# A change to a kernel

A Trainium2 kernel in raw Bass. Each change is traced through the code before it is run; then its result is given, and at the end why.

## The inputs

From the reference program:

~~~python
kernel_name = 'mk_decoder_postln_d1_seqx_r8_9e42a9'
~~~

The reference program's inputs, by name, type and shape:

~~~text
x: float32 [8, 128, 512]
ctx_4096: float32 [8, 128, 512]
L0_attn_scales_q: float32 [4, 4096]
L0_attn_scales_k: float32 [4, 1024]
L0_attn_scales_v: float32 [4, 1024]
L0_attn_scales_o: float32 [32, 512]
L0_attn_qw_q: int32 [512, 4096]
L0_attn_qw_k: int32 [512, 1024]
L0_attn_qw_v: int32 [512, 1024]
L0_attn_qw_o: int32 [4096, 512]
L0_xattn_Wq: float32 [512, 512]
L0_xattn_bq: float32 [512]
L0_xattn_Wk: float32 [512, 512]
L0_xattn_bk: float32 [512]
L0_xattn_Wv: float32 [512, 512]
L0_xattn_bv: float32 [512]
L0_ffn_weight: float32 [512, 512]
L0_ffn_lora_A: float32 [8, 512, 16]
L0_ffn_lora_B: float32 [8, 16, 512]
L0_ffn_gw1: float32 [32, 512]
L0_ffn_gb1: float32 [32]
L0_ffn_ln_gamma: float32 [32]
L0_ffn_ln_beta: float32 [32]
L0_ffn_gw2: float32 [8, 32]
L0_ffn_gb2: float32 [8]
~~~

## The kernel

This version passes the check below. Parts that the changes do not touch are left out, as marked.

~~~python
from contextlib import ExitStack
import numpy as np
import concourse.bass as bass
from concourse import mybir
F32 = mybir.dt.float32
F32R = mybir.dt.float32r
BF16 = mybir.dt.bfloat16
I32 = mybir.dt.int32
U32 = mybir.dt.uint32
ALU = mybir.AluOpType
ACT = mybir.ActivationFunctionType
AX = mybir.AxisListType
P = 128
NB = 8
T = NB * P
D = 512
KC = D // P
NKV = 8
QPK = 4
NT = 2 + QPK
HALF = T // 2
LOW = P // 2
SC = 2 * (P + LOW)
BPH = NB // 2
ZERO = 8.0
SCALE = 1.0 / float(np.sqrt(P))
NEG = -3.0e38
XH = 16
XD = D // XH
XSCALE = 1.0 / float(np.sqrt(XD))
E = 8
R = 16
ER = E * R
GH = 4 * E
CAPACITY = float(int(3.0 * T / E))
ALPHA = 1.0 / R
EPS = 1e-5
# ... lines 38 to 44 stand in the diff
POOL_WEIGHTS = [0, 1, 2]
ACT_WEIGHTS = [3, 4, 5]
ARENA = 32768
HEADS_AT = 20480
OUTS = QPK * KC
RING = 3
LAST = 2 * NKV - 1
PRODUCTS = (
    "G0 G1 G2 G3 G4 G5 G6 G7 G8 O0 G9 O1 G10 G11 G12 G13 O2 O3 G14 G15 G16 O4 O5 G17 O6 G18 G19 O7 G20 O8 G21 "
    "O9 G22 G23 O10 O11 O12 O13 O14 O15").split()
FIRST_TILES = [0, 2, 3, 4, 5, 1]
FIRST_SUMS = "0.1 0.2 2.1 0.3 2.2 3.1 2.3 3.2 4.1 3.3 4.2 5.1 4.3 5.2 1.1 5.3 1.2 1.3".split()
TURNS = "V T0 T1 W0 T2 T3 W1".split()
def wait(eng, sem, value):
    if isinstance(value, int) and value <= 0:
        return
    eng.wait_ge(sem, value)
def build(nc, t, out):
    with ExitStack() as ctx:
        def sb(name, shape, dt=F32):
            return ctx.enter_context(nc.sbuf_tensor(name, shape, dt))
        def sem(name):
            return ctx.enter_context(nc.semaphore(name))
        with ExitStack() as first:
            x_hi = first.enter_context(nc.sbuf_tensor("x_hi", [P, KC, T], F32R))
            x_lo = first.enter_context(nc.sbuf_tensor("x_lo", [P, KC, T], F32R))
        late = sb("late", [P, 2 * KC * T])
        with ExitStack() as first:
            w_sb = first.enter_context(nc.sbuf_tensor("w_sb", [P, NT, KC, P], F32R))
        w_area = sb("w_area", [P, NT * KC * P])
        y = sb("y", [P, NB, D])
        consts = sb("consts", [P, 2 * P + 8 * P])
        ident = consts[:, 0:P]
        ident_b = sb("ident_b", [P, P], BF16)
        mask_b = sb("mask_b", [P, 7 * LOW], BF16)
        small = sb("small", [P, 512])
        scales = sb("scales", [P, NKV * NT * KC])
        out_scales = sb("out_scales", [P, NKV * OUTS])
        wo_sb = sb("wo_sb", [P, QPK, D], F32R)
        minus_ident = sb("minus_ident", [P, P], F32R)
        with ExitStack() as first:
            first.enter_context(nc.sbuf_tensor("before_heads", [P, HEADS_AT], F32))
            heads_hi = first.enter_context(nc.sbuf_tensor("heads_hi", [P, 2, QPK, HALF], F32R))
            heads_lo = first.enter_context(nc.sbuf_tensor("heads_lo", [P, 2, QPK, HALF], F32R))
        arena = sb("arena", [P, ARENA])
        at = [0]
        def carve(*shape, base=None):
            n = int(np.prod(shape))
            if base is not None:
                at[0] = base
            a = at[0]
            at[0] += n
            assert at[0] <= ARENA, at[0]
            v = arena[:, a:a + n]
            if len(shape) == 2:
                return v.rearrange("p (a b) -> p a b", b=shape[1])
            if len(shape) == 3:
                return v.rearrange("p (a b c) -> p a b c", b=shape[1], c=shape[2])
            return v
        w_int = carve(NT * KC * P).bitcast(I32).rearrange("p (c g n) -> p c g n", c=NT, g=KC)
        wo_int = carve(QPK * D).bitcast(I32).rearrange("p (h n) -> p h n", h=QPK)
        q_t = carve(QPK, T)
        q_blocks = q_t.rearrange("p a b -> p (a b)").rearrange("p (b l h m q) -> p b l h m q", b=NB, l=2, h=2, m=2)
        k_t = carve(T)
        v_sb = carve(NB, P)
        raw = carve(RING, HALF)
        turned = carve(2, HALF)
        raw_cos = carve(2, HALF)
        probs = carve(2, 2 * SC)
        probs_t = carve(2 * SC)
        out_part = carve(2, HALF)
        assert at[0] <= HEADS_AT - KC * HALF, at[0]
        k2_halves = [carve(KC, HALF, base=HEADS_AT - KC * HALF), late[:, 3072:3072 + KC * HALF].rearrange("p (a b) -> p a b", b=HALF)]
        def scale_of(j, c, g):
            return scales[:, bass.ds((NT * KC) * j + (KC * c + g), 1)]
        def out_scale_of(j, u):
            return out_scales[:, bass.ds(OUTS * j + u, 1)]
        def y_of(half, nt):
            return y[:, half * BPH:(half + 1) * BPH, nt * P:(nt + 1) * P]
        mask = consts[:, P:2 * P]
# ... lines 125 to 134 left out
        def score_part(i):
            return slice(P * i, P * i + P) if i < 2 else slice(2 * P + LOW * (i - 2), 2 * P + LOW * (i - 1))
# ... lines 137 to 145 left out
        def low_tokens(b):
            start = P * b + LOW * (b % 2)
            return slice(start, start + LOW)
# ... lines 149 to 159 left out
        xs = carve(NB, XH * P, base=0)
# ... lines 161 to 167 left out
        x_max = late[:, 0:XH * P]
# ... lines 169 to 221 left out
        ps = ctx.enter_context(nc.psum_tensor("ps", [P, 8, 512], F32))
# ... lines 223 to 292 left out
        scored2 = sem("scored2")
        scores2_copied = sem("scores2_copied")
        scores2_copied_too = sem("scores2_copied_too")
# ... lines 296 to 329 left out
        def wait_weights(eng, j, c):
            if j == 0:
                wait(eng, w_ready, place(0, c) + 1)
            elif c in ACT_WEIGHTS:
                wait(eng, act_w_ready, len(ACT_WEIGHTS) * (j - 1) + ACT_WEIGHTS.index(c) + 1)
            else:
                wait(eng, w_ready, NT + len(POOL_WEIGHTS) * (j - 1) + POOL_WEIGHTS.index(c) + 1)
        def wait_all_weights(eng, j):
            wait(eng, w_ready, NT + len(POOL_WEIGHTS) * j)
            wait(eng, act_w_ready, len(ACT_WEIGHTS) * j)
# ... lines 340 to 343 left out
        def wait_out_read(eng, p, u):
            if out_by_act(u):
                wait(eng, out_scaled, KC * p + u // KC + 1)
            else:
                wait(eng, out_added, DVE_TILES * QPK * p + dve_index(u) + 1)
        def scaled_count(p, c, g):
            if p == 0:
                return FIRST_SUMS.index(f"{c}.{g}") + 1
            return (GROUPS - NT) * p + (KC - 1) * c + g
        def summed_count(p, c):
            return scaled_count(p, c, KC - 1)
        def place(p, c):
            return FIRST_TILES.index(c) if p == 0 else c
        def product_bank(name):
            return product_ps[PRODUCTS.index(name) % 4]
        def first_bank(u):
            return first_ps[(KC * place(0, u // KC) + u % KC) % len(first_ps)]
        def group_bank(p, u):
            if p == 0:
                return banks[first_bank(u)]
            return product_bank(f"G{u}")
        def raw_of(p, c):
            return raw_first[:, c, :] if p == 0 else raw[:, c % RING, :]
        def wait_group_read(eng, p, u):
            if u % KC == 0:
                wait(eng, act_scaled, NT * p + place(p, u // KC) + 1)
            else:
                wait(eng, dve_scaled, scaled_count(p, u // KC, u % KC))
        def out_bank(p, u):
            if p == LAST - 1:
                return banks[(1, 2, 7)[u % 3]]
            if p == LAST:
                return product_ps[u % 4]
            return product_bank(f"O{u}")
        def wait_turn_bank(f, name):
            at, body = TURNS.index(name) - 1, f
            while body >= -1:
                if at < 0:
                    at, body = at + len(TURNS), body - 1
                if TURNS[at] == "V" and -1 <= body < LAST:
                    wait(nc.tensor, v_ready, body + 2)
                    return
                if TURNS[at][0] == "W" and body >= 0:
                    wait(nc.tensor, heads_ready, BPH * body + 2 * int(TURNS[at][1:]) + 2)
                    return
                if TURNS[at][0] == "T" and body >= 0:
                    wait(nc.tensor, probs_t_ready, BPH * body + int(TURNS[at][1:]) + 1)
                    return
                at -= 1
        def wait_product_bank(f, name):
            if f == -1:
                u = int(name[1:])
                before = KC * place(0, u // KC) + u % KC - len(first_ps)
                if before >= 0:
                    wait_group_read(nc.tensor, 0, KC * FIRST_TILES[before // KC] + before % KC)
                return
            at, body = PRODUCTS.index(name) - 4, f
            while body >= 0:
                if at < 0:
                    at, body = at + len(PRODUCTS), body - 1
                    continue
                kind, u = PRODUCTS[at][0], int(PRODUCTS[at][1:])
                if kind == "G" and body < LAST:
                    wait_group_read(nc.tensor, body + 1, u)
                    return
                if kind == "O" and body >= 1:
                    wait_out_read(nc.tensor, body - 1, u)
                    return
                at -= 4
            bank = (0, 1, 2, 7)[PRODUCTS.index(name) % 4]
            places = [KC * c + g for c in FIRST_TILES for g in range(KC)]
            wait_group_read(nc.tensor, 0, [u for u in places if first_bank(u) == bank][-1])
        def att_bank(b):
            return banks[6 if b % 2 == 0 else 4]
        def x_cut_bank(g):
            return banks[6 if g % 2 == 0 else 5]
        def turn_y_bank(b):
            return banks[(1, 2, 7)[b % 3]] if b < BPH else banks[5 + b % 2]
        def turn2_bank(layer, b):
            if layer == 1:
                return banks[5]
            return banks[3 + b % 2] if b < BPH else banks[5 + b % 2]
        def proj2_bank(i):
            if i < KC:
                return banks[0]
# ... lines 429 to 437 stand in the diff
            return RT * (p - 1) + ROPE_TILES.index(c)
        def wait_ring(eng, p, c):
            if p == 0:
                return
            if c == RING + 1:
                wait(eng, v_turned, p + 1)
            elif c >= RING:
                wait(eng, cos_done, rope_index(p, c - RING) + 1)
                wait(eng, sin_done, rope_index(p, c - RING) + 1)
            elif p > 1:
                wait(eng, cos_done, rope_index(p - 1, c + RING) + 1)
                wait(eng, sin_done, rope_index(p - 1, c + RING) + 1)
        @block.sync
        def _(sp):
            def load_x(half, g):
                sp.dma_start(x_stage[:, half, g, :],
                             t["x_t"][:, g, half * HALF:(half + 1) * HALF]).then_inc(x_in[half][g], 16)
            def load_first_w(c):
                sp.dma_start(w_int[:, c], t["qkv"][0][:, c]).then_inc(w_first_in[c], 16)
            load_x(0, 0)
            load_first_w(0)
            for g in range(1, KC):
                load_x(0, g)
            sp.dma_start(scales[:, :], t["qkv_scales"]).then_inc(scales_in, 16)
            load_first_w(2)
            load_first_w(3)
            sp.dma_start(consts[:, :], t["consts"]).then_inc(consts_in, 16)
            for c in FIRST_TILES[3:]:
                load_first_w(c)
            def load_wo_piece(j, k):
                if k == 0:
                    wait(sp, wo_ready, QPK * j)
                if k < QPK:
                    sp.dma_start(wo_int[:, k, :], t["o"][j][:, k, :]).then_inc(wo_in, 16)
            def load_w_pieces(j, tiles):
                if 0 in tiles:
                    wait_all_weights(sp, j - 1)
                for c in tiles:
                    sp.dma_start(w_int[:, c], t["qkv"][j][:, c]).then_inc(w_in, 16)
            def turn(p, c):
                wait(sp, dve_scaled, summed_count(p, c))
                i = rope_index(p, c)
                if i > 1:
                    wait(sp, rotated, RT + i - 1)
                for a, b in ((0, 64), (64, 0)):
                    sp.dma_start(turned[a:a + 64, i % 2, :], raw[b:b + 64, c % RING, :]).then_inc(turned_in[i % 2], 16)
            def turn_first(c):
                wait(sp, dve_scaled, summed_count(0, c))
                i = ROPE_TILES.index(c)
                for a, b in ((0, 64), (64, 0)):
                    sp.dma_start(turned_first[a:a + 64, i, :], raw_first[b:b + 64, c, :]).then_inc(first_turned_in[i], 16)
            turn_first(0)
            load_x(1, 0)
            load_x(1, 1)
            turn_first(2)
            load_x(1, 2)
            load_x(1, 3)
            for c in ROPE_TILES[2:]:
                turn_first(c)
            for k in range(QPK):
                load_wo_piece(0, k)
            load_w_pieces(1, range(NT))
            sp.dma_start(out_scales[:, :], t["o_scales"]).then_inc(out_scales_in, 16)
            sp.dma_start(bias_qk[:, :], t["bias_qk"]).then_inc(params_in, 16)
            sp.dma_start(gw2_t[:, :], t["gw2_t"]).then_inc(params_in, 16)
            sp.dma_start(params[:, :], t["params"].partition_broadcast(P)).then_inc(params_in, 16)
            W_PIECES = [(0, 1), (2,), (3,), (4,), (5,)]
            def first_phase(j):
                for k, c in enumerate(ROPE_TILES):
                    turn(2 * j + 1, c)
                    if j == 0 and k < BPH:
                        sp.dma_start(y[:, 2 * k:2 * k + 2, :], t["x"][:, 2 * k:2 * k + 2, :]).then_inc(y_in, 16)
                    if j in (1, 2) and k < KC:
                        half = slice((j - 1) * HALF, j * HALF)
                        sp.dma_start(ctx_t[:, k, half], t["ctx_t"][:, k, half]).then_inc(ctx_in, 16)
            def second_phase(j):
                for k, c in enumerate(ROPE_TILES):
                    turn(2 * j + 2, c)
                    load_wo_piece(j + 1, k)
                    if j + 2 < NKV:
# ... lines 518 to 539 left out
        def _(pool):
# ... lines 541 to 554 left out
            def rotate(p, c):
# ... lines 556 to 560 left out
                dst = by_block(k_t[:, half * HALF:(half + 1) * HALF]) if c == 0 else q_out(c - 2, half)
                nc.gpsimd.tensor_tensor(dst, by_block(raw_cos[:, i % 2, :]), by_block(turned[:, i % 2, :]),
                                        ALU.add).then_inc(rotated, 1)
            def add_part(p, u):
# ... lines 565 to 567 left out
                dst = y_of(p % 2, u % KC)
                nc.gpsimd.tensor_tensor(dst, by_tile(out_part[:, k % 2, :]), dst, ALU.add).then_inc(part_added, 1)
# ... lines 570 to 612 left out
            def first_cos(c):
                i = ROPE_TILES.index(c)
# ... lines 615 to 617 left out
            def first_sin(c):
                i = ROPE_TILES.index(c)
# ... lines 620 to 622 left out
            def first_total(c):
                i = ROPE_TILES.index(c)
                wait(pool, first_cos_done[i], 1)
                wait(pool, first_sin_done[i], 1)
                dst = by_block(k_t[:, 0:HALF]) if c == 0 else q_out(c - 2, 0)
                nc.gpsimd.tensor_tensor(dst, by_block(cos_first[:, i, :]), by_block(turned_first[:, i, :]),
# ... lines 629 to 647 left out
            def inverse_deviation(layer, first, count):
                nonlocal groups
                groups += 1
                pool.wait_ge(tile_stats, layer * NB + first + count)
                nc.gpsimd.tensor_scalar(var_eps[:, first:first + count], mean_var[:, first:first + count, 1], EPS, 1.0,
                                        ALU.add, ALU.mult).then_inc(eps_added, 1)
                pool.wait_ge(eps_added, groups)
                nc.gpsimd.tensor_tensor(rstd[:, first:first + count], var_eps[:, first:first + count],
                                        minus_half[:, 0:count], ALU.pow).then_inc(rstd_ready, 1)
# ... lines 657 to 662 left out
            for first, count in LN_GROUPS[1]:
                inverse_deviation(1, first, count)
            pool.wait_ge(gate_var, 1)
            nc.gpsimd.tensor_tensor(g_rstd, g_var, minus_half[:, :], ALU.pow).then_inc(gate_rstd, 1)
            for first, count in LN_GROUPS[2]:
                inverse_deviation(2, first, count)
        @block.scalar
        def _(act):
            def cut_x(half, g):
                act.wait_ge(x_in[half][g], 16)
                nc.scalar.activation(x_hi[:, g, half * HALF:(half + 1) * HALF],
                                     x_stage[:, half, g, :], ACT.Copy).then_inc(x_hi_ready, 1)
            def first_weights(c):
                act.wait_ge(w_first_in[c], 16)
                nc.scalar.activation(w_sb[:, c], w_int[:, c], ACT.Copy, bias=-ZERO).then_inc(w_ready, 1)
# ... lines 678 to 682 left out
            def scale_group(p, c):
                wait(act, group_done, GROUPS * p + KC * place(p, c) + 1)
                wait_ring(act, p, c)
                nc.scalar.activation(raw_of(p, c), group_bank(p, KC * c), ACT.Copy,
# ... lines 687 to 696 left out
            def seed_mask(n):
# ... lines 698 to 700 left out
                nc.scalar.activation(score_ps[s][:, 0:SC], mask_of(s), ACT.Copy).then_inc(mask_seeded, 1)
            def normalise(n):
                s = n % BPH
                wait(act, inv_ready, n + 1)
                for i in range(QPK):
                    part = probs_part(n, i)
                    last = nc.scalar.activation(part, part, ACT.Copy, scale=row_inv[:, s, i:i + 1])
                last.then_inc(probs_ready, 1)
            def copy_probs(n):
                part = slice(2 * P, 6 * P) if n % 2 else slice(0, 2 * P)
                wait(act, probs_turned, n + 1)
                wait(act, pv_done, n // 2)
                nc.scalar.activation(probs_t[:, part], turn_ps[:, 0:4 * P if n % 2 else 2 * P], ACT.Copy).then_inc(probs_t_ready, 1)
            def copy_heads(n):
                p, b = n // BPH, n % NB
                half, q = b // BPH, slice((b % BPH) * P, (b % BPH + 1) * P)
                wait(act, pv_done, n // 2 + 1)
                wait(act, out_done, OUTS * (p - 1))
                nc.scalar.activation(heads_by_block(heads_hi[:, half, :, q]), heads_of(n), ACT.Copy).then_inc(heads_hi_ready, 1)
            def scale_out(p, u):
# ... lines 721 to 723 left out
                nc.scalar.activation(out_part[:, k % 2, :], out_bank(p, u), ACT.Copy,
                                     scale=out_scale_of(p // 2, u)).then_inc(out_scaled, 1)
            def copy_v(p):
# ... lines 727 to 729 left out
                nc.scalar.activation(v_sb[:, half * BPH:(half + 1) * BPH, :].rearrange("p b d -> p (b d)"),
                                     turn_ps[:, :], ACT.Copy).then_inc(v_ready, 1)
            def copy_k2(i):
                n, half = i % KC, i // (2 * KC)
                act.wait_ge(proj2_done, UNIT_ORDER.index(i) + 1)
                nc.scalar.activation(k2_halves[half][:, n, :], proj2_bank(i), ACT.Identity,
                                     bias=bias_qk[:, 4 + n:5 + n]).then_inc(proj2_copied, 1)
            def convert(j, c):
                wait(act, w_in, 16 * NT * j)
                wait(act, group_done, GROUPS * (2 * j - 1) + KC * (c + 1))
                nc.scalar.activation(w_sb[:, c], w_int[:, c], ACT.Copy, bias=-ZERO).then_inc(act_w_ready, 1)
            def convert_wo(j, h):
                wait(act, wo_in, 16 * QPK * (j + 1))
                wait(act, out_done, OUTS * (2 * j - 1) + KC * (h + 1))
                nc.scalar.activation(wo_sb[:, h, :], wo_int[:, h, :], ACT.Copy, bias=-ZERO).then_inc(wo_ready, 1)
# ... lines 745 to 781 left out
                exp(1)
                norm(0)
                copy_values()
                seed(3)
                scale_groups(3)
                exp(2)
                outs(3)
                copy_turned(0)
                norm(1)
                seed(4)
                scale_groups(4)
                in_weights(3)
                copy_turned(1)
                norm(2)
                exp(3)
                copy_head(0)
                copy_head(1)
                outs(7)
                scale_groups(5)
                norm(3)
                copy_turned(2)
                weights(0)
                seed(5)
                copy_turned(3)
                weights(1)
                in_weights(4)
                outs(11)
                in_weights(5)
                weights(2)
                copy_head(2)
                copy_head(3)
                weights(3)
                outs(15)
            def copy_x_lo(g):
                act.wait_ge(x_cut, g + 1)
                nc.scalar.activation(x_lo[:, g, HALF:], x_cut_bank(g), ACT.Copy).then_inc(x_lo_ready, 1)
            first_weights(2)
            scale_group(0, 0)
            first_weights(3)
            scale_group(0, 2)
            first_weights(4)
            act.wait_ge(consts_in, 16)
            nc.scalar.activation(minus_ident[:, :], ident, ACT.Copy, scale=-1.0).then_inc(mask_ready, 1)
            scale_group(0, 3)
            first_weights(5)
            nc.scalar.activation(ident_b[:, :], ident, ACT.Copy).then_inc(mask_ready, 1)
            scale_group(0, 4)
            first_weights(1)
            cut_x(1, 0)
            scale_group(0, 5)
            cut_x(1, 1)
            scale_group(0, 1)
            cut_x(1, 2)
            copy_x_lo(0)
            cut_x(1, 3)
            copy_x_lo(1)
            nc.scalar.activation(mask_b[:, 0:4 * LOW].rearrange("p (a k) -> p a k", k=P), mask.unsqueeze(1).broadcast_to([P, 2, P]),
                                 ACT.Copy).then_inc(mask_ready, 1)
            nc.scalar.activation(mask_b[:, 4 * LOW:7 * LOW].rearrange("p (a k) -> p a k", k=LOW),
                                 mask[:, 0:LOW].unsqueeze(1).broadcast_to([P, 3, LOW]), ACT.Copy).then_inc(mask_ready, 1)
            copy_x_lo(2)
            copy_x_lo(3)
            copy_v(0)
            phase(0)
            act.wait_ge(out_scales_in, 16)
            for f in range(1, LAST):
                phase(f)
            act.wait_ge(params_in, 48)
            def copy_y(b):
                act.wait_ge(y_turned, b + 1)
                nc.scalar.activation(y[:, b, :], turn_y_bank(b), ACT.Copy).then_inc(y_ready, 1)
            def copy_x_t(layer, b, dst):
                act.wait_ge(x_turned, layer * NB + b + 1)
                at = b if layer == 1 else b % BPH
                nc.scalar.activation(dst[:, :, at * P:(at + 1) * P],
                                     turn2_bank(layer, b).rearrange("p (c q) -> p c q", c=KC), ACT.Copy).then_inc(x_t_ready, 1)
            def copy_q2(i):
                n, half = i % KC, i // (2 * KC + KC)
                act.wait_ge(proj2_done, UNIT_ORDER.index(i) + 1)
                nc.scalar.activation(q2_halves[half][:, n, :], proj2_bank(i), ACT.Identity,
# ... lines 862 to 870 stand in the diff
            def seed_bias(b):
                i = 4 * KC + b
                wait(act, proj2_copied, i - 2)
                nc.scalar.activation(proj2_bank(i), bias_v, ACT.Copy).then_inc(bias_seeded, 1)
            def copy_v2(b):
                i = 4 * KC + b
                act.wait_ge(proj2_done, UNIT_ORDER.index(i) + 1)
                nc.scalar.activation(v2[:, b, :], proj2_bank(i), ACT.Copy).then_inc(proj2_copied, 1)
            n = BPH * LAST
            exps(n)
            seed_mask(n + 2)
            scale_out(LAST - 1, 3)
            copy_k2(0)
            exps(n + 1)
            seed_mask(n + 3)
            normalise(n)
            scale_out(LAST - 1, 7)
            normalise(n + 1)
            copy_probs(n)
            exps(n + 2)
            copy_probs(n + 1)
            exps(n + 3)
            copy_k2(1)
            copy_heads(n)
            normalise(n + 2)
            copy_heads(n + 1)
            scale_out(LAST - 1, 11)
            normalise(n + 3)
            copy_probs(n + 2)
            scale_out(LAST - 1, 15)
            copy_probs(n + 3)
            copy_k2(2)
            copy_y(0)
            copy_heads(n + 2)
            copy_heads(n + 3)
            copy_y(1)
            copy_y(2)
            copy_y(3)
            copy_k2(3)
            copy_x_t(0, 0, x2_halves[0])
            copy_x_t(0, 1, x2_halves[0])
            scale_out(LAST, 3)
            copy_x_t(0, 2, x2_halves[0])
            copy_x_t(0, 3, x2_halves[0])
            scale_out(LAST, 7)
            scale_out(LAST, 11)
            scale_out(LAST, 15)
            copy_q2(4)
            wait(act, part_added, QPK * 2 * NKV)
            for b in range(BPH):
                copy_y(BPH + b)
            for i in range(5, 8):
                copy_q2(i)
            for b in range(BPH):
                copy_x_t(0, BPH + b, x2_halves[1])
            for b in range(BPH):
                copy_scores2(b)
            act.wait_ge(params_in, 64)
            copy_k2(8)
            copy_k2(9)
            exps2(0)
            copy_k2(10)
            exps2(1)
            copy_k2(11)
            exps2(2)
            copy_q2(12)
            exps2(3)
            for i in range(13, 16):
                copy_q2(i)
            for b in range(BPH):
                copy_scores2(BPH + b)
            copy_v2(0)
            seed_bias(3)
            act.wait_ge(apart2_ready, 1)
            nc.scalar.activation(x_c, x_c, ACT.Exp, scale=XSCALE).then_inc(factor2_ready, 1)
            exps2(4)
            copy_v2(1)
            seed_bias(4)
            exps2(5)
            exps2(6)
# ... lines 951 to 957 left out
            def copy_att(b):
                act.wait_ge(pv2_done, b + 1)
                wait(act, att_turned, b - 1)
                nc.scalar.activation(att_t[:, b % 2, :], att_bank(b), ACT.Copy).then_inc(att_copied, 1)
# ... lines 962 to 972 left out
            for k in range(2):
                act.wait_ge(hid_turned, 1)
                nc.scalar.activation(hid_t[0:GH, k * 512:(k + 1) * 512], banks[6 + k][0:GH, :], ACT.Copy).then_inc(hid_t_ready, 1)
            act.wait_ge(diff_ready, 1)
            nc.scalar.activation(g_e2, g_diff, ACT.Exp).then_inc(e2_ready, 1)
            for k in range(2):
                act.wait_ge(tmp_turned, 1)
                nc.scalar.activation(tmp_t[:, k * 512:(k + 1) * 512], banks[6 + k], ACT.Copy).then_inc(tmp_t_ready, 1)
        @block.vector
        def _(dve):
            def cut_x(half, g):
                part = slice(half * HALF, (half + 1) * HALF)
                dve.wait_ge(x_hi_ready, KC * half + g + 1)
                nc.vector.tensor_tensor(x_lo[:, g, part], x_stage[:, half, g, :], x_hi[:, g, part].bitcast(F32),
# ... lines 987 to 1000 left out
            def maxima(n):
                s, bank = n % BPH, score_ps[n % 2]
                wait(dve, scored, n + 1)
                nc.vector.tensor_reduce(neg_max[:, s, 0:2], bank[:, 0:2 * P].rearrange("p (h k) -> p h k", k=P),
                                        AX.X, ALU.max, negate=True)
                nc.vector.tensor_reduce(neg_max[:, s, 2:4], bank[:, 2 * P:SC].rearrange("p (h k) -> p h k", k=LOW),
                                        AX.X, ALU.max, negate=True).then_inc(max_done, 1)
# ... lines 1008 to 1011 left out
            def cut_heads(n):
                b = n % NB
                half, q = b // BPH, slice((b % BPH) * P, (b % BPH + 1) * P)
# ... lines 1015 to 1017 left out
            def add_out(p, u):
# ... lines 1019 to 1021 left out
                dst = y_of(p % 2, u % KC)
                nc.vector.scalar_tensor_tensor(dst, by_tile(out_bank(p, u)), out_scale_of(p // 2, u), dst,
# ... lines 1024 to 1078 left out
            def first_cos(c):
                i = ROPE_TILES.index(c)
# ... lines 1081 to 1083 left out
            def first_sin(c):
                i = ROPE_TILES.index(c)
                wait(dve, first_turned_in[i], 32)
                nc.vector.tensor_tensor(by_pair(turned_first[:, i, :]), by_pair(turned_first[:, i, :]),
                                        every_pair(sin_of(c)), ALU.mult).then_inc(first_sin_done[i], 1)
            def first_total(c):
                i = ROPE_TILES.index(c)
                wait(dve, first_cos_done[i], 1)
                wait(dve, first_sin_done[i], 1)
                nc.vector.tensor_tensor(q_out(c - 2, 0), by_block(cos_first[:, i, :]), by_block(turned_first[:, i, :]),
                                        ALU.add).then_inc(rotated, 1)
            for name in FIRST_SUMS:
                first_sum(name)
            first_sin(3)
            first_total(3)
            first_cos(5)
            first_sin(4)
            first_total(4)
            first_sin(5)
            first_total(5)
            phase(0)
            dve.wait_ge(y_in, 16 * BPH)
            dve.wait_ge(out_scales_in, 16)
            for f in range(1, LAST):
                phase(f)
            rstds = 0
            def layernorm_stats(layer, first, count, after=None, value=0):
                for b in range(first, first + count):
                    if after is not None:
                        dve.wait_ge(after, value + b + 1)
                    nc.vector.bn_stats(stats[:, b, :], y[:, b, :]).then_inc(stats_done, 1)
                dve.wait_ge(rstd_ready, rstds)
                for b in range(first, first + count):
                    dve.wait_ge(stats_done, layer * NB + b + 1)
                    nc.vector.bn_aggr(mean_var[:, b, :], stats[:, b, :]).then_inc(tile_stats, 1)
            def layernorm_apply(layer, first, count):
                nonlocal rstds
                rstds += 1
                dve.wait_ge(rstd_ready, rstds)
                dve.wait_ge(tile_stats, layer * NB + first + count)
                for b in range(first, first + count):
                    nc.vector.tensor_scalar(y[:, b, :], y[:, b, :], mean_var[:, b, 0:1], rstd[:, b:b + 1],
                                            ALU.subtract, ALU.mult).then_inc(normed, 1)
            def outs_before(*products):
                for u in products:
                    add_out(LAST - 1, u)
            n = BPH * LAST
            maxima(n)
            maxima(n + 1)
            outs_before(0, 1, 2)
            inverse(n)
            outs_before(4)
            inverse(n + 1)
            outs_before(5, 6, 8)
            maxima(n + 2)
            outs_before(9)
            inverse(n + 2)
            maxima(n + 3)
            outs_before(10)
            cut_heads(n)
            inverse(n + 3)
            cut_heads(n + 1)
            outs_before(12, 13, 14)
            cut_heads(n + 2)
            cut_heads(n + 3)
            layernorm_stats(0, 0, 2, y_ready)
            layernorm_apply(0, 0, 2)
            layernorm_stats(0, 2, 2, y_ready)
            layernorm_apply(0, 2, 2)
            for u in range(OUTS):
                if not out_by_act(u):
                    add_out(LAST, u)
            for first, count in LN_GROUPS[0][2:]:
                layernorm_stats(0, first, count, y_ready)
                layernorm_apply(0, first, count)
            soft_steps = 0
            def step(ins):
                nonlocal soft_steps
                soft_steps += 1
                ins.then_inc(soft_step, 1)
                dve.wait_ge(soft_step, soft_steps)
            def over_groups(v):
                return v.unsqueeze(1).broadcast_to([P, 16, P])
# ... lines 1167 to 1173 stand in the diff
                                      ).then_inc(scores2_copied_too, 1)
            def maximum2(h):
                for b in range(BPH * h, BPH * (h + 1)):
# ... lines 1177 to 1191 stand in the diff
                first = BPH * h
                for b in range(first + 1, first + BPH):
                    dve.wait_ge(exp2_done, b + 1)
                    step(nc.vector.tensor_tensor(x_sum, xs[:, SLOT[b], :], xs[:, SLOT[first], :] if b == first + 1 else x_sum,
                                                 ALU.add))
                fold(x_sum, ALU.add, x_s[h])
            maximum2(0)
            shift(0)
            add_exps(0)
            maximum2(1)
            step(nc.vector.tensor_tensor(x_m[1], x_m[1], x_m[0], ALU.max))
            nc.vector.tensor_tensor(x_c, x_m[0], x_m[1], ALU.subtract).then_inc(apart2_ready, 1)
            shift(1)
            dve.wait_ge(factor2_ready, 1)
            step(nc.vector.tensor_tensor(x_s[0], x_s[0], x_c, ALU.mult))
            add_exps(1)
            step(nc.vector.tensor_tensor(x_s[1], x_s[1], x_s[0], ALU.add))
            step(nc.vector.reciprocal(x_r[1], x_s[1]))
            step(nc.vector.tensor_tensor(x_r[0], x_r[1], x_c, ALU.mult))
            def weigh(b):
                nc.vector.tensor_tensor(by_group(xs[:, SLOT[b], :]), by_group(xs[:, SLOT[b], :]), over_groups(x_r[b // BPH]),
                                        ALU.mult).then_inc(weights2_ready, 1)
            def add_attended(b):
                dve.wait_ge(att_turned, b + 1)
                nc.vector.tensor_tensor(y[:, b, :].rearrange("p (d h) -> p d h", h=XH),
                                        banks[7].rearrange("p (h d) -> p d h", h=XH),
                                        y[:, b, :].rearrange("p (d h) -> p d h", h=XH), ALU.add).then_inc(attended2, 1)
            def add_main(b):
                dve.wait_ge(main_done, b + 1)
                nc.vector.tensor_tensor(y[:, b, :], banks[3 + b % 2], y[:, b, :], ALU.add).then_inc(main_added, 1)
            dve.wait_ge(normed, NB)
            weigh(0)
            weigh(1)
            for b in range(2, NB):
                weigh(b)
                add_attended(b - 2)
                if b % 2 == 1:
                    layernorm_stats(1, b - 3, 2, attended2)
                elif b > 2:
                    layernorm_apply(1, b - 4, 2)
            add_attended(6)
            layernorm_apply(1, 4, 2)
            add_attended(7)
            layernorm_stats(1, 6, 2, attended2)
            layernorm_apply(1, 6, 2)
            steps = 0
            def then(ins):
                nonlocal steps
                steps += 1
                ins.then_inc(gate_step, 1)
                dve.wait_ge(gate_step, steps)
            def tiles_of(v, n):
                return v.unsqueeze(1).broadcast_to([P, NB, n])
            def across(v, n):
                return v.unsqueeze(2).broadcast_to([P, NB, n])
            dve.wait_ge(params_in, 64)
            def first_products(k):
                count = min(3, NB - 3 * k)
                return ps[:, k, 0:count * (GH + ER)].rearrange("p (b c) -> p b c", b=count), slice(3 * k, 3 * k + count), count
            for k in range(3):
                products, tiles, count = first_products(k)
                dve.wait_ge(hidden_done, tiles.stop)
                ins = nc.vector.tensor_tensor(hid[:, tiles, :], products[:, :, 0:GH],
                                              gb1_b.unsqueeze(1).broadcast_to([P, count, GH]), ALU.add)
            then(ins)
            then(nc.vector.tensor_reduce(g_mean, hid, AX.X, ALU.add))
            then(nc.vector.tensor_scalar(g_mean, g_mean, 1.0 / GH, None, ALU.mult))
            then(nc.vector.tensor_tensor(hid, hid, across(g_mean, GH), ALU.subtract))
            then(nc.vector.tensor_tensor(hid_sq, hid, hid, ALU.mult))
            then(nc.vector.tensor_reduce(g_var, hid_sq, AX.X, ALU.add))
            nc.vector.tensor_scalar(g_var, g_var, 1.0 / GH, EPS, ALU.mult, ALU.add).then_inc(gate_var, 1)
            add_main(0)
            dve.wait_ge(gate_rstd, 1)
            then(nc.vector.tensor_tensor(hid, hid, across(g_rstd, GH), ALU.mult))
            then(nc.vector.tensor_tensor(hid, hid, tiles_of(gamma_b, GH), ALU.mult))
            then(nc.vector.tensor_tensor(hid, hid, tiles_of(beta_b, GH), ALU.add))
            nc.vector.tensor_scalar(hid, hid, 0.0, None, ALU.max).then_inc(hid_ready, 1)
            add_main(1)
            add_main(2)
            dve.wait_ge(gates_done, 1)
# ... lines 1272 to 1279 left out
            for k in range(2):
                ins = nc.vector.tensor_tensor(onehot[:, :, k * E:(k + 1) * E], tiles_of(numbers, E),
# ... lines 1282 to 1290 left out
            for k in range(2):
                ins = nc.vector.tensor_tensor(gated[:, :, k * E:(k + 1) * E], onehot[:, :, k * E:(k + 1) * E],
# ... lines 1293 to 1298 left out
            for k in range(3):
                products, tiles, count = first_products(k)
                nc.vector.tensor_tensor(tmp[:, tiles, :].rearrange("p b (e r) -> p b e r", r=R),
                                        products[:, :, GH:].rearrange("p b (e r) -> p b e r", r=R),
                                        w_exp[:, tiles, :].unsqueeze(3).broadcast_to([P, count, E, R]),
                                        ALU.mult).then_inc(tmp_ready, 1)
            add_main(4)
            for k, (first, count) in enumerate(LN_GROUPS[2]):
                for b in range(first, first + count):
# ... lines 1308 to 1315 left out
                dve.wait_ge(lora_added, min(first + count, APART))
                if first + count > APART:
                    dve.wait_ge(main_added, first + count)
                layernorm_stats(2, first, count)
# ... lines 1320 to 1323 left out
        def _(pe):
            def project(p, c, g):
# ... lines 1326 to 1332 left out
                for k, part in enumerate((x_hi, x_lo)):
                    mm = nc.tensor.matmul(group_bank(p, u), w_sb[:, c, g, :],
                                          part[:, g, half * HALF:(half + 1) * HALF],
                                          start=(k == 0), stop=(k == 1))
                mm.then_inc(group_done, 1)
            def scores(n):
# ... lines 1339 to 1345 left out
                for i in range(QPK):
                    low = i >= 2
                    queries = q_blocks[:, b, b % 2 if low else 1 - b % 2, i % 2].rearrange("p m q -> p (m q)")
                    keys = k_t[:, low_tokens(b) if low else slice(b * P, (b + 1) * P)]
# ... lines 1350 to 1370 left out
            def weigh_v(pair):
# ... lines 1372 to 1379 left out
                for i in range(2):
                    rows = slice(LOW * i, LOW * (i + 1))
# ... lines 1382 to 1384 left out
            def project_out(p, u):
# ... lines 1386 to 1401 left out
                for k, part in enumerate((heads_hi, heads_lo)):
                    mm = nc.tensor.matmul(out_bank(p, u), wo_sb[:, h, nt * P:(nt + 1) * P], part[:, half, h, :],
# ... lines 1404 to 1469 left out
            def stay_busy(count):
                for _ in range(count):
                    nc.tensor.matmul(banks[6][:, 0:7 * LOW], mask_b[:, 0:P], mask_b[:, :],
                                     start=True, stop=True)
            def cut_x(g):
                pe.wait_ge(x_hi_ready, KC + g + 1)
                wait(pe, x_lo_ready, KC + g - 1)
                part = slice(HALF, T)
                nc.tensor.matmul(x_cut_bank(g), ident, x_stage[:, 1, g, :], start=True, stop=False)
                nc.tensor.matmul(x_cut_bank(g), minus_ident[:, :], x_hi[:, g, part], start=False, stop=True).then_inc(x_cut, 1)
# ... lines 1480 to 1518 left out
            def scores2(b):
                wait_scores2_copied(pe, b - 1)
                half, tokens = b // BPH, slice((b % BPH) * P, (b % BPH + 1) * P)
                for n in range(KC):
                    for i in range(4):
                        rows = slice(XD * i, XD * i + XD)
                        mm = nc.tensor.matmul(scores2_banks(b)[:, i, n * P:(n + 1) * P], k2_halves[half][rows, n, tokens],
                                              q2_halves[half][rows, n, tokens], start=True, stop=True)
                mm.then_inc(scored2, 1)
# ... lines 1528 to 1624 left out
            def attend(b):
# ... lines 1626 to 1628 left out
                for n in range(KC):
                    for i in range(4):
                        h = 4 * n + i
                        mm = nc.tensor.matmul(att_bank(b)[32 * i:32 * i + 32, n * P:(n + 1) * P], v2[:, b, h * XD:(h + 1) * XD],
                                              xs[:, SLOT[b], (KC * i + n) * P:(KC * i + n + 1) * P], start=True, stop=True)
# ... lines 1634 to 1789 left out
~~~

## The check

Each version is built for the chip and then run in the instruction-level simulator with its race detector on. The run must end, and the outputs must be finite and agree with the reference within bounds. A version can fail by a data race, a semaphore race, a deadlock, NaN or inf, wrong values, a read of memory that it has not written, or a refusal by the build. The simulator fills memory that was never written with NaN and refuses most reads of bytes that still belong to an earlier tile.

## Change 1, to the kernel above

~~~diff
--- before.py
+++ after.py
@@ -38,7 +38,9 @@
 LN_GROUPS = [[(0, 2), (2, 2), (4, 2), (6, 2)], [(0, 2), (2, 2), (4, 2), (6, 2)], [(0, 2), (2, 2), (4, 2), (6, 1), (7, 1)]]
 UNITS = 24
 UNIT_ORDER = list(range(UNITS))
-SHARED = [0, 1, 4, 5]
+SHARED = [0, 1, 4]
+CROSSED = [5, 6, 7]
+READ_TOO = SHARED + CROSSED
 SLOT = [4, 5, 6, 7, 0, 1, 2, 3]
 APART = 5
 ROPE_TILES = [0, 2, 3, 4, 5]
@@ -429,9 +431,11 @@
             if i < 2 * KC:
                 return banks[(3, 4, 0, 1)[i - KC]]
             return banks[i % 3]
+        def act_copies(count):
+            return count + len([b for b in CROSSED if b < count])
         def wait_scores2_copied(eng, count):
-            wait(eng, scores2_copied, count)
-            wait(eng, scores2_copied_too, len([b for b in range(count) if b in SHARED]))
+            wait(eng, scores2_copied, act_copies(count))
+            wait(eng, scores2_copied_too, len([b for b in READ_TOO if b < count]))
         def scores2_banks(b):
             return ps[:, 4 * (b % 2):4 * (b % 2) + 4, :]
         def rope_index(p, c):
@@ -862,9 +866,13 @@
                                      bias=bias_qk[:, n:n + 1]).then_inc(proj2_copied, 1)
             def copy_scores2(b):
                 act.wait_ge(scored2, b + 1)
-                part = slice(0, 2 if b in SHARED else 4)
+                part = slice(0, 2 if b in READ_TOO else 4)
                 nc.scalar.activation(xs[:, SLOT[b], 0:512 * part.stop], scores2_banks(b)[:, part, :].rearrange("p a n -> p (a n)"),
                                      ACT.Copy).then_inc(scores2_copied, 1)
+                if b in CROSSED:
+                    act.wait_ge(scores2_copied_too, READ_TOO.index(b) + 1)
+                    nc.scalar.activation(xs[:, SLOT[b], 1024:2048], scores2_banks(b)[:, 2:4, :].rearrange("p a n -> p (a n)"),
+                                         ACT.Copy).then_inc(scores2_copied, 1)
             def exps2(b):
                 act.wait_ge(shifted2, b + 1)
                 nc.scalar.activation(xs[:, SLOT[b], :], xs[:, SLOT[b], :], ACT.Exp, scale=XSCALE).then_inc(exp2_done, 1)
@@ -1167,7 +1175,9 @@
             def by_group(v):
                 return v.rearrange("p (g q) -> p g q", q=P)
             def fold(v, op, dst):
-                step(nc.vector.tensor_reduce(dst, v.rearrange("p (g q) -> p q g", q=P), AX.X, op))
+                for n in (1024, 512, 256):
+                    step(nc.vector.tensor_tensor(v[:, 0:n], v[:, 0:n], v[:, n:2 * n], op))
+                step(nc.vector.tensor_tensor(dst, v[:, 0:P], v[:, P:2 * P], op))
             def copy_half(b):
                 dve.wait_ge(scored2, b + 1)
                 nc.vector.tensor_copy(xs[:, SLOT[b], 1024:2048], scores2_banks(b)[:, 2:4, :].rearrange("p a n -> p (a n)")
@@ -1177,15 +1187,30 @@
                     if b in SHARED:
                         copy_half(b)
                 for b in range(BPH * h + 1, BPH * (h + 1)):
-                    maximum_with(h, b)
+                    if b in CROSSED:
+                        maximum_crossed(h, b)
+                    else:
+                        maximum_with(h, b)
                 fold(x_max, ALU.max, x_m[h])
             def maximum_with(h, b):
                 first = BPH * h
                 wait_scores2_copied(dve, b + 1)
                 step(nc.vector.tensor_tensor(x_max, xs[:, SLOT[b], :], xs[:, SLOT[first], :] if b == first + 1 else x_max,
                                              ALU.max))
+            def maximum_crossed(h, b):
+                first = BPH * h
+                other = xs[:, SLOT[first], :] if b == first + 1 else x_max
+                if b == first + 1:
+                    wait_scores2_copied(dve, first + 1)
+                dve.wait_ge(scored2, b + 1)
+                nc.vector.tensor_tensor(x_max[:, 1024:2048], scores2_banks(b)[:, 2:4, :].rearrange("p a n -> p (a n)"),
+                                        other[:, 1024:2048], ALU.max).then_inc(scores2_copied_too, 1)
+                dve.wait_ge(scores2_copied, act_copies(b) + 1)
+                step(nc.vector.tensor_tensor(x_max[:, 0:1024], xs[:, SLOT[b], 0:1024], other[:, 0:1024], ALU.max))
+                dve.wait_ge(scores2_copied_too, READ_TOO.index(b) + 1)
             def shift(h, *tiles):
                 for b in tiles or range(BPH * h, BPH * (h + 1)):
+                    dve.wait_ge(scores2_copied, act_copies(b + 1))
                     nc.vector.tensor_tensor(by_group(xs[:, SLOT[b], :]), by_group(xs[:, SLOT[b], :]), over_groups(x_m[h]),
                                             ALU.subtract).then_inc(shifted2, 1)
             def add_exps(h):
~~~

### Trace

1. Hunks in order.
 - Constants: `SHARED` becomes [0, 1, 4]; new `CROSSED = [5, 6, 7]`, `READ_TOO = [0, 1, 4, 5, 6, 7]`.
 - `act_copies(count)` and `wait_scores2_copied`: thresholds on `scores2_copied` and `scores2_copied_too`.
 - `copy_scores2` (scalar engine): for b in CROSSED, first half [0:1024], then after `scores2_copied_too` the second half [1024:2048].
 - `fold` (vector): a strided reduce becomes in-place halving on `x_max`/`x_sum`.
 - `maximum2`, `maximum_crossed`, `shift`: a maximum read straight from PSUM, plus a new wait in `shift`.

2. Counts. `scores2_copied` increments in scalar order: b=0..4 give 1..5; b=5 gives 6, 7; b=6 gives 8, 9; b=7 gives 10, 11. `act_copies`: 5→5, 6→7, 7→9, 8→11. `act_copies(b)+1` for b=5 is 6, for b=6 is 8, for b=7 is 10: the first-half copies. `scores2_copied_too`: copy_half 0→1, 1→2, 4→3, crossed 5→4, 6→5, 7→6. `READ_TOO.index(5)+1` = 4, index(6)+1 = 5, index(7)+1 = 6. The counts agree.

3. PSUM banks. `scores2_banks(b)` is banks 0-3 for even b, 4-7 for odd b. For b=5, scalar reads banks 4, 5 while vector reads 6, 7; different banks. Scalar then waits `scores2_copied_too` ≥ 4 before reading 6, 7, after the vector read has completed. Two readers of one bank would raise a collision by the Trainium skill's PSUM page, and the wait separates them. For b=4, `copy_half` reads banks 2, 3 while scalar reads 0, 1. For b=2 and 3 the scalar engine alone reads all four.

4. TensorE reuse. `scores2(b)` begins with `wait_scores2_copied(pe, b - 1)`. For b=6: count 5 gives copied ≥ 5, too ≥ 3: score 4's banks 0-3 are released. For b=7: count 6 gives copied ≥ 7, too ≥ 4: score 5's both halves are read. For b=5: count 4 gives copied ≥ 4, too ≥ 2. This covers tile 3, the earlier user of banks 4-7. Other calls of the function after scores 6 and 7 lie in left-out lines; if they use counts up to 8, they require 11 and 6, both reachable. A left-out wait that names `scores2_copied` with a literal count cannot be checked.

5. Could the second phase deadlock? Scalar runs `for b in range(BPH): copy_scores2(BPH + b)`: tile 4, tile 5 first half, wait too ≥ 4. Vector order is `maximum2(0); shift(0); add_exps(0); maximum2(1)`. `add_exps(0)` needs `exp2_done` 4; `exps2(0..3)` come earlier on scalar than `copy_scores2(4)`. So vector reaches `maximum2(1)` without anything from the second group. It runs copy_half(4) (scored2 ≥ 5), then `maximum_crossed(1, 5)`: `wait_scores2_copied(dve, 5)` needs copied 5, too 3; both come from tile 4. Then scored2 ≥ 6, the read, too 4. Scalar's second half then proceeds. Vector waits copied ≥ 6, satisfied by scalar's first half, issued before scalar's wait. Tile 6: scored2 ≥ 7 needs too ≥ 3, copied ≥ 5; fine. Tile 7: scored2 ≥ 8 needs copied 7, which scalar reaches after too 4. No cycle appears. Scalar `copy_v2(0)` and `seed_bias(3)` follow all copies, and need PE projections placed after the scores in the left-out lines as before; banks 0-2 for `proj2_bank` wait presumably on copies there.

6. Does the scalar's wait before `apart2_ready` cycle with vector? Vector's `maximum2(1)` fold needs nothing more from scalar; then `apart2_ready` fires and `shift(1)` waits copied ≥ 7 for b=5, 9, 11 for 6 and 7, all issued earlier than scalar's `apart2_ready` wait. It closes. `shift(0)` waits copied ≥ 1..4, already met.

7. `shift` for crossed tiles: reads and writes xs SLOT[b] in full. Second half written by scalar's second copy, waited by 7/9/11. For b=4: second half by vector's own copy_half, covered by too ≥ 3 waited before. Then `exps2` waits `shifted2`. Who else occupies the slots? `SLOT` for 4..7 is 0..3, for 0..3 is 4..7; `xs` starts at arena base 0. The second-half write goes to the same bytes as the former copy, in the same scalar position or later; any guard for earlier tenants precedes `copy_scores2` as formerly. Previously SHARED tile 5's second half was vector-written, now scalar-written; earlier tenants read before scores2 projections are done in both cases.

8. `x_max = late[:, 0:XH * P]`, 2048 columns, being overwritten while `x_sum` is elsewhere or the same in left-out lines. In `maximum_crossed(1, 5)`: write to x_max[1024:2048] with reads of xs SLOT[4]. Earlier x_max users were stepped (fold ends with a step), and `add_exps(0)` is stepped also. If x_sum aliases x_max, steps still order it. For b=6: `other` is x_max; the second half was written at b=5 and waited by `dve.wait_ge(scores2_copied_too, 4)` at the end; first half by step. In-place with exact alignment; vector reads one PSUM input and one SBUF input, which the skill's PSUM page permits (at most one tensor input from PSUM). Output F32.

9. Is the end wait on `scores2_copied_too` a semaphore race? All its increments are by vector in order; value 4 can be met only by the fourth. `copy_half(4)` increments 3, no overlap: wait too ≥ 3 precedes crossed 5's increment. For first phase, copy_half(0), (1) are successive increments on one strict FIFO engine, unchanged. `scores2_copied` is incremented by scalar alone in order. Vector's increment 4 to 5 lies after its own wait on 4. Scalar waits too ≥ 4 while vector may already be at 5? Tile 6's crossed read can raise 5 before scalar's ≥ 4 wait; a monotone ≥ stays met.

10. `fold`: first round reads v[0:1024] and v[1024:2048], writes the former; stepped each time. 512, 256 then v[0:128] with v[128:256] to dst. Group layout is g major, q minor, as `by_group`; halving over g sums 16 groups: 16→8→4→2→1. Correct. The pattern for `x_sum` and `x_max` destroys scratch only: after fold, x_max is not read until rewritten at b == first + 1 (h=1, b=5: other = xs). In h=0, b=1 goes to `maximum_with`, which uses xs SLOT[0]; same for add_exps. Dst `x_m[h]` shape [P, 128] presumably: `over_groups(x_m[h])` takes unsqueeze(1) to [P,16,P], so [P, P]. Legal.

11. `maximum_with` in h=0, b=1..3: `wait_scores2_copied(dve, b+1)` gives copied 2..4, too 2. At h=1 none call it. Does the vector see tile 4's second half, its own? too ≥ 3 waited. First half: copied ≥ 5. Good. First-half step of x_max [0:1024] for b=5 reads xs SLOT[5] with copied ≥ 6 met, SLOT[4] covered.

12. Scalar's second copy writes xs[1024:2048] of tile 5 while vector's step reads xs [0:1024]: disjoint. PE overwriting banks 6, 7 requires both. `attend` and `weigh` wait later; `weigh(5)` follows `add_exps(1)` with exp2_done. PE users of banks after the last scores: vector finishes reading tile 7's banks 6, 7 at too 6, scalar's re-read ends at copied 11. `proj2_bank` waits in left-out lines are presumably through `wait_scores2_copied`; `x_cut_bank` is earlier. For `proj2_bank` banks 0-2: tile 6 needs copied 9, too 5, via count 7; helper gives it. Scalar's own `seed_bias(3)` writes proj2 bank i=19, 19 % 3 = bank 1 after tile 6's reads: banks 0, 1 read by scalar itself, and `wait(act, proj2_copied, 17)`, met by `copy_v2(0)`, covers those reads; PE's earlier write there is ordered through the `proj2_done` wait in `copy_v2(0)`, as before. `seed_bias(4)`: i=20, bank 2. Bank 2 of tile 6 is read by vector, too 5, which scalar waited for in tile 6's second half. That closes the new cross-engine hazard.

13. Forecast: no fault found. The riskiest access is the vector read of banks 6, 7 beside the scalar's later re-read, closed by `act.wait_ge(scores2_copied_too, READ_TOO.index(b) + 1)`. The remaining doubt is left-out waits on these semaphores with fixed counts. The expectation is a pass.

Verdict before the run: it passes the check (chance of passing: 83 in 100).

### Result

The version passed the check. It also gave the right result on a Trainium2 chip.

## Why change 1 passed

A near version failed with a data race:

~~~text
PsumBankConflict: PSUM bank conflict (core 0): DVE READ(ps) and the earlier Activation READ(ps) both use PSUM bank 4, partitions 0-31, and nothing orders them: the earlier instruction is Activation instruction #995 and engine DVE is only synchronized with Activation instructions through #994.
Prior Instruction I-3655 : ACT Activation wait:S[scored2]>=6 out=[dt.float32@arena_set+2048:[[32768, 128], [1, 2048]]] in=[dt.float32@ps_set+2048:[[4096, 128], [1, 2048]], 0, 1, 0] func=ActivationFunctionType.Copy  update:S[scores2_copied]++1
[cut]
~~~

From that version to this one:

~~~diff
--- before.py
+++ after.py
@@ -40,5 +40,6 @@
 UNIT_ORDER = list(range(UNITS))
 SHARED = [0, 1, 4]
-READ_TOO = [0, 1, 4, 5, 6, 7]
+CROSSED = [5, 6, 7]
+READ_TOO = SHARED + CROSSED
 SLOT = [4, 5, 6, 7, 0, 1, 2, 3]
 APART = 5
@@ -431,6 +432,8 @@
                 return banks[(3, 4, 0, 1)[i - KC]]
             return banks[i % 3]
+        def act_copies(count):
+            return count + len([b for b in CROSSED if b < count])
         def wait_scores2_copied(eng, count):
-            wait(eng, scores2_copied, count)
+            wait(eng, scores2_copied, act_copies(count))
             wait(eng, scores2_copied_too, len([b for b in READ_TOO if b < count]))
         def scores2_banks(b):
@@ -864,7 +867,11 @@
             def copy_scores2(b):
                 act.wait_ge(scored2, b + 1)
-                part = slice(0, 2 if b in SHARED else 4)
+                part = slice(0, 2 if b in READ_TOO else 4)
                 nc.scalar.activation(xs[:, SLOT[b], 0:512 * part.stop], scores2_banks(b)[:, part, :].rearrange("p a n -> p (a n)"),
                                      ACT.Copy).then_inc(scores2_copied, 1)
+                if b in CROSSED:
+                    act.wait_ge(scores2_copied_too, READ_TOO.index(b) + 1)
+                    nc.scalar.activation(xs[:, SLOT[b], 1024:2048], scores2_banks(b)[:, 2:4, :].rearrange("p a n -> p (a n)"),
+                                         ACT.Copy).then_inc(scores2_copied, 1)
             def exps2(b):
                 act.wait_ge(shifted2, b + 1)
@@ -1181,17 +1188,9 @@
                         copy_half(b)
                 for b in range(BPH * h + 1, BPH * (h + 1)):
-                    if b in READ_TOO and b not in SHARED:
-                        maximum_from_banks(h, b)
+                    if b in CROSSED:
+                        maximum_crossed(h, b)
                     else:
                         maximum_with(h, b)
                 fold(x_max, ALU.max, x_m[h])
-            def maximum_from_banks(h, b):
-                first = BPH * h
-                if b == first + 1:
-                    wait_scores2_copied(dve, b)
-                dve.wait_ge(scored2, b + 1)
-                nc.vector.tensor_tensor(x_max, scores2_banks(b).rearrange("p a n -> p (a n)"),
-                                        xs[:, SLOT[b - 1], :] if b == first + 1 else x_max, ALU.max).then_inc(scores2_copied_too, 1)
-                dve.wait_ge(scores2_copied_too, READ_TOO.index(b) + 1)
             def maximum_with(h, b):
                 first = BPH * h
@@ -1199,7 +1198,18 @@
                 step(nc.vector.tensor_tensor(x_max, xs[:, SLOT[b], :], xs[:, SLOT[first], :] if b == first + 1 else x_max,
                                              ALU.max))
+            def maximum_crossed(h, b):
+                first = BPH * h
+                other = xs[:, SLOT[first], :] if b == first + 1 else x_max
+                if b == first + 1:
+                    wait_scores2_copied(dve, first + 1)
+                dve.wait_ge(scored2, b + 1)
+                nc.vector.tensor_tensor(x_max[:, 1024:2048], scores2_banks(b)[:, 2:4, :].rearrange("p a n -> p (a n)"),
+                                        other[:, 1024:2048], ALU.max).then_inc(scores2_copied_too, 1)
+                dve.wait_ge(scores2_copied, act_copies(b) + 1)
+                step(nc.vector.tensor_tensor(x_max[:, 0:1024], xs[:, SLOT[b], 0:1024], other[:, 0:1024], ALU.max))
+                dve.wait_ge(scores2_copied_too, READ_TOO.index(b) + 1)
             def shift(h, *tiles):
                 for b in tiles or range(BPH * h, BPH * (h + 1)):
-                    dve.wait_ge(scores2_copied, b + 1)
+                    dve.wait_ge(scores2_copied, act_copies(b + 1))
                     nc.vector.tensor_tensor(by_group(xs[:, SLOT[b], :]), by_group(xs[:, SLOT[b], :]), over_groups(x_m[h]),
                                             ALU.subtract).then_inc(shifted2, 1)
~~~

The riskiest place is where ScalarE and VectorE both read the same score banks for tiles 5, 6 and 7. In the near version ScalarE copied all four banks of such a tile while `maximum_from_banks` read the same four. Its wait for tile 5 covered only earlier copies, and `dve.wait_ge(scored2, b + 1)` ordered it against TensorE alone.

The message fits tile 5: the Activation waits `scored2` >= 6, reads 2048 columns from ps offset 2048 (bank 4), and writes arena offset 2048, which is `SLOT[5]` = 1. VectorE was synchronized only through instruction #994, not #995.

The deciding rule is on the PSUM skill page, and the message agrees: two engines reading one bank and quadrant at once collide, reads included.

Now the halves cross. ScalarE takes banks 4 and 5 of tile 5 while VectorE takes 6 and 7. ScalarE reads 6 and 7 only after `act.wait_ge(scores2_copied_too, READ_TOO.index(b) + 1)`. VectorE takes its other half from `xs` after `dve.wait_ge(scores2_copied, act_copies(b) + 1)`, so it does not read banks 4 and 5 for tile 5. `act_copies` counts the doubled increments, and `shift` waits 7, 9 and 11 for tiles 5, 6 and 7.

The trace in hindsight. The forecast was right. Step 3 decided it: it separated the halves by bank and named the wait before the second ScalarE read; step 2 recounts to 11 and 6 final increments. Steps 4 and 9 also recount, as do the `fold` halving in step 10 and banks 1 and 2 for units 19 and 20 in step 12. Steps 5 and 12 rested on left-out lines with "presumably", step 10 assumed the shape of `x_m[h]`, and step 4 left open other users of `scores2_copied`. The passing run settles those doubts for this version in the simulator, and the correct chip result agrees with it.

To carry over. When a second engine is made to read a PSUM result that another engine also copies out, check bank by bank that a wait separates the two reads, and recount every threshold on a semaphore whose increments per tile have changed.
